# A change to a kernel

A Trainium2 kernel in raw Bass. Each change is traced through the code before it is run; then its result is given, and at the end why.

## The inputs

From the reference program:

~~~python
kernel_name = 'mk_vit_tower_d2_tok_img1024_r4_d17c4e'
~~~

The reference program's inputs, by name, type and shape:

~~~text
x: float32 [16, 3, 96, 96]
L0_tok_W: float32 [256, 768]
L0_tok_b: float32 [256]
L0_tok_cls_token: float32 [1, 1, 256]
L0_tok_pos_embed: float32 [1, 37, 256]
L0_attn_W_kv: float32 [256, 64]
L0_attn_g_kv: float32 [64]
L0_attn_W_kdec: float32 [64, 256]
L0_attn_W_vdec: float32 [64, 256]
L0_attn_W_q: float32 [256, 128]
L0_attn_W_qdec: float32 [128, 256]
L0_attn_W_krope: float32 [256, 512]
L0_attn_W_qrope: float32 [128, 512]
L0_attn_W_o: float32 [256, 256]
L0_ffn_shared_up: float32 [1, 256, 1024]
L0_ffn_shared_down: float32 [1, 1024, 256]
L0_ffn_routed_up: float32 [8, 256, 1024]
L0_ffn_routed_down: float32 [8, 1024, 256]
L0_ffn_router_w: float32 [256, 8]
L1_attn_w_in: float32 [256, 256]
L1_attn_w_x: float32 [256, 96]
L1_attn_w_dt: float32 [64, 256]
L1_attn_b_dt: float32 [256]
L1_attn_A_log: float32 [256, 16]
L1_attn_Dp: float32 [256]
L1_ffn_gate_weight: float32 [64, 256]
L1_ffn_e_bias: float32 [64]
L1_ffn_w1: float32 [64, 128, 256]
L1_ffn_w2: float32 [64, 256, 128]
L1_ffn_w3: float32 [64, 128, 256]
L1_ffn_shared_gate: float32 [256, 256]
L1_ffn_shared_up: float32 [256, 256]
L1_ffn_shared_down: float32 [256, 256]
~~~

## The kernel

This version passes the check below. Parts that the changes do not touch are left out, as marked.

~~~python
from contextlib import ExitStack
import numpy as np
import concourse.bass as bass
from concourse import mybir
F32 = mybir.dt.float32
BF16 = mybir.dt.bfloat16
ALU = mybir.AluOpType
ACT = mybir.ActivationFunctionType
AX = mybir.AxisListType
P = 128
B = 16
T = 37
NT = B * T
NTILE = -(-NT // P)
ROWS = [min(P, NT - P * t) for t in range(NTILE)]
NPAD = NTILE * P
HALF = NT // 2
D = 256
# ... lines 19 to 21 left out
NH, HD, RD = 16, 16, 32
R_KV, R_Q = 64, 128
SCALE = float(HD + RD) ** -0.5
IMGS = 3
GR = IMGS * T
GROUPS = [(g * GR, min(GR, NT - g * GR)) for g in range(-(-NT // GR))]
NG = len(GROUPS)
MASKED = -1e30
PROBS = 4
# ... lines 31 to 45 left out
NS = 16
R_DT = 64
# ... lines 48 to 68 left out
N_AT, RANK_AT, COLS_AT, SUMS_AT = 500, 504, 0, 216
# ... lines 70 to 73 left out
def vit_tower(nc, A, out):
    ctx = ExitStack()
    with ctx:
# ... lines 77 to 80 left out
        PS = ctx.enter_context(nc.psum_tensor("PS", [P, 8, 512], F32))
# ... lines 82 to 90 left out
        identb = sb("identb", [P, P], BF16)
# ... lines 92 to 94 left out
        before = sb("before", [P, 8, 8])
# ... lines 96 to 100 left out
        wo = sb("wo", [P, 2, D])
        wvdec = sb("wvdec", [R_KV, D])
        w_in = sb("w_in", [P, 2, D])
        w_x = sb("w_x", [P, 2, R_DT + 2 * NS])
        w_dt = sb("w_dt", [R_DT, D])
        b_dt = sb("b_dt", [P, 2])
        w_inT = sb("w_inT", [P, 2, D])
        sel_f = sb("sel_f", [NS, 3, P])
        BC = 48
        dtlow_w = sb("dtlow_w", [R_DT, D])
        dt_w = sb("dt_w", [P, 2, D])
        bc_w = sb("bc_w", [P, 2, BC])
# ... lines 113 to 119 left out
        def views(*shapes):
            at, out_ = 0, []
# ... lines 122 to 139 left out
        (qk, vpad, OT, kvn, qc, wkac, rt) = views(
            (P, (2, 4, 2, NT)), (GR, (NG, NH, 32)), (P, (2, NT)), (R_KV, (NT,)), (P, (NT,)), (R_KV, (4, P)),
            (P, (2, 4, NT)))
        rope_at = SCR_ROPE
        prob = scratch[0:GR, rope_at:rope_at + PROBS * 8 * GR].rearrange("p (b h n) -> p b h n", b=PROBS, h=8)
# ... lines 145 to 157 left out
        mx = sb("mx", [GR, NH])
# ... lines 159 to 254 left out
        scan_in = sem("scan_in")
# ... lines 256 to 268 left out
        v_mm, v_ready, pool_zeroed = sem("v_mm"), sem("v_ready"), sem("pool_zeroed")
        s_mm, s_shift, max_ready = sem("s_mm"), sem("s_shift"), sem("max_ready")
        exp_ready, rope_add = sem("exp_ready"), sem("rope_add")
# ... lines 272 to 278 left out
        dve_zeroed = sem("dve_zeroed")
# ... lines 280 to 290 left out
        dtw_mm, dtw_ready = sem("dtw_mm"), sem("dtw_ready")
# ... lines 292 to 326 left out
        YT_PARTS = ((0, 3 * P), (3 * P, NT - 3 * P))
# ... lines 328 to 336 left out
        def out_bank(x, grp, last=False):
# ... lines 338 to 342 left out
        def loop_end(eng, at):
            return eng.value_load(lists[0:1, at:at + 1], min_val=1, max_val=LOOPS_MAX)
        def loop_ends(eng):
            return [loop_end(eng, at) for at in (LA_AT, LB_AT, LC_AT, LM_AT)]
        def store_rows(eng, t, both):
# ... lines 348 to 351 left out
            eng.dma_start(out[t * P:t * P + ROWS[t], :], h[0:ROWS[t], t, :]).then_inc(out_done, 16)
# ... lines 353 to 360 left out
        XT_BANK = (0, 2, 0, 3)
# ... lines 362 to 367 left out
        def _(sp):
# ... lines 369 to 374 left out
            for dst, name in ((wkv[:, :, :], "wkv"), (wq[:, :, :], "wq"), (g_kv[:, :], "g_kv"),
                              (wkac, "wkac"), (ropet[:, :, :], "ropet"), (wvdec[:, :], "wvdec"), (wo[:, :, :], "wo"),
                              (maskb[:, :, :], "maskb"), (identb[:, :], "identb")):
# ... lines 378 to 386 left out
            for dst, name in ((w_in[:, :, :], "w_in"), (w_x[:, :, :], "w_x"), (w_dt[:, :], "w_dt"),
                              (b_dt[:, :], "b_dt"), (a_log[:, :, :], "a_log"), (d_p[:, :], "d_p"),
                              (sel[:, :, :], "sel"), (w_inT[:, :, :], "w_inT"), (sel_f[:, :, :], "sel_f")):
                sp.dma_start(dst, A[name]).then_inc(scan_in, 16)
# ... lines 391 to 403 left out
            for t in range(NTILE):
                xn_landed(sp, 1, t)
                sp.dma_start(xrow[t * P:t * P + ROWS[t], :], xn[0:ROWS[t], t, :]).then_inc(xg_in, 16)
# ... lines 407 to 438 left out
            for n in range(2, NS):
# ... lines 440 to 444 left out
            for t in range(NTILE):
                xn_landed(sp, 3, t)
                sp.dma_start(xg[t * P:t * P + ROWS[t], 0:D], xn[0:ROWS[t], t, :]).then_inc(xg_in, 16)
# ... lines 448 to 467 left out
            sp.dma_start(xg[4 * P:NT, D:XGW], gates1[0:ROWS[4], 4, :]).then_inc(xg_in, 16)
            def load_experts(i, at, items):
                for s in range(SLOTS1):
                    x = i * 2 + (4 + s)
                    e = load_up(bass.ds(at(i, s), 1), x, s)
# ... lines 473 to 483 left out
            for q in range(2):
                sp.wait_ge(acc_done[q], both * 32 + 16 * ZEROED)
                sp.dma_start(acc_sb[:, q, 0:4, :], acc[q][0:4 * P, :].rearrange("(t p) d -> p t d", p=P)).then_inc(acc_in[q], 16)
                sp.dma_start(acc_sb[0:ROWS[4], q, 4, :], acc[q][4 * P:NT, :]).then_inc(acc_in[q], 16)
            for t in (4, 0, 2):
                store_rows(sp, t, both)
# ... lines 490 to 495 stand in the diff
        def _(pool):
            nc.gpsimd.memset(vpad[:, :, :, :], 0.0).then_inc(pool_zeroed, 1)
            nc.gpsimd.memset(zeros[:, :], 0.0).then_inc(pool_zeroed, 1)
            for k in range(7):
# ... lines 500 to 502 left out
                nc.gpsimd.tensor_tensor(qk[:, u % 2, m, 0, :], r[:, 0, :], r[:, 1, :], ALU.subtract)
                nc.gpsimd.tensor_tensor(qk[:, u % 2, m, 1, :], r[:, 2, :], r[:, 3, :], ALU.add).then_inc(rope_done, 1)
            for u in range(2 * NG):
# ... lines 506 to 508 left out
                nc.gpsimd.tensor_tensor(prob[0:rows, u % PROBS, :, 0:rows], prob[0:rows, u % PROBS, :, 0:rows],
# ... lines 510 to 527 left out
            for t in range(NTILE):
                for k in range(K0):
                    nc.gpsimd.indirect_dma_start(
                        rows_by_expert, bass.IndirectOffsetOnAxis(ap=slots[0:ROWS[t], k, t:t + 1], axis=0),
                        xn[0:ROWS[t], t, :], None).then_inc(sorted_out, 16)
# ... lines 533 to 540 left out
            def fetch(k):
                for t in range(NTILE):
                    nc.gpsimd.indirect_dma_start(
                        yg[0:ROWS[t], k, t, :], None, rows_by_expert,
                        bass.IndirectOffsetOnAxis(ap=slots[0:ROWS[t], k, t:t + 1], axis=0)).then_inc(yg_in[k][t], 16)
# ... lines 546 to 560 left out
            nc.gpsimd.tensor_tensor(rest[32:32 + NS, :], inpT, inp3[0:NS, :], ALU.subtract).then_inc(inp_rest, 1)
            pool.wait_ge(inp_part, 2)
            nc.gpsimd.tensor_tensor(rest[64:64 + NS, :], rest[32:32 + NS, :], inp3[32:32 + NS, :], ALU.subtract).then_inc(inp_rest, 1)
            pool.wait_ge(inp_rest, 2)
            for n in range(NS - 1):
# ... lines 566 to 607 left out
            nc.gpsimd.tensor_tensor(h[0:ROWS[4], 4, :], h[0:ROWS[4], 4, :], acc_sb[0:ROWS[4], 1, 4, :], ALU.add).then_inc(last_added, 1)
        @block.scalar
        def _(act):
            steps = [0]
            def link(ins):
                steps[0] += 1
                ins.then_inc(act_step, 1)
                act.wait_ge(act_step, steps[0])
            def layernorm(l):
# ... lines 617 to 626 left out
                nc.scalar.copy(xT[:, 1, a * P:b * P], PS[:, XT_BANK[l] + 1, 0:(b - a) * P]).then_inc(xT_hi, 1)
# ... lines 628 to 636 left out
                nc.scalar.activation(kvrow[:, t, :], PS[:, KV_BANK[t], 0:R_KV], ACT.Copy,
                                     scale=rrms[:, t:t + 1]).then_inc(kvrow_kvn_ready, 1)
            act.wait_ge(kvq_mm, NTILE + 2)
            nc.scalar.activation(kvn, PS[0:R_KV, 4:6, :].rearrange("p b n -> p (b n)")[:, 0:NT], ACT.Copy,
# ... lines 641 to 647 stand in the diff
                return last
            def keep_v(i):
                act.wait_ge(v_mm, i + 1)
                if i < NG // 2 - 1:
                    v_of(i, 2 * i, 2, GR).then_inc(v_ready, 1)
                else:
                    v_of(i, 2 * i, 1, GR)
                    v_of(i, 2 * i + 1, 1, GROUPS[-1][1]).then_inc(v_ready, 1)
            keep_v(0)
            def exps_of_heads(g):
                rows = GROUPS[g][1]
                if 2 * g >= PROBS:
                    act.wait_ge(pt_mm, 2 * (2 * g - PROBS) + 2)
                    act.wait_ge(p_ready, 2 * (g - 2) + 1)
                for j in range(2):
# ... lines 663 to 669 stand in the diff
            def exps(u):
                rows = GROUPS[u // 2][1]
                p = prob[0:rows, u % PROBS, :, 0:rows]
                act.wait_ge(s_shift, u // 2 + 1)
                nc.scalar.activation(p, p, ACT.Exp).then_inc(exp_ready, 1)
            def keep_transposed(u, qs=(0, 1)):
# ... lines 676 to 679 left out
                for q in qs:
                    k = 2 * u + q
                    act.wait_ge(pt_mm, k + 1)
                    nc.scalar.copy(probT[0:rows, u % 4, 4 * q:4 * q + 4, 0:rows],
                                   PS[0:rows, 4 + k % 2, 0:4 * GR].rearrange("p (c n) -> p c n", c=4)[:, :, 0:rows]).then_inc(pt_ready[q], 1)
            def keep_output(g):
                c0, rows = GROUPS[g]
                act.wait_ge(pv_mm, g + 1)
                nc.scalar.copy(OT[:, :, c0:c0 + rows],
                               PS[:, 7, 0:2 * GR].rearrange("p (m n) -> p m n", m=2)[:, :, 0:rows]).then_inc(o_ready, 1)
            for g in range(NG):
                exps_of_heads(g)
# ... lines 692 to 702 stand in the diff
            keep_output(NG - 2)
            keep_transposed(2 * NG - 1, (0,))
            keep_output(NG - 1)
# ... lines 706 to 711 stand in the diff
                nc.scalar.activation(hT0[:, f, :].rearrange("p (b n) -> p b n", b=2),
                                     PS[:, 2 * z:2 * z + 2, 0:HALF], ACT.Gelu).then_inc(gelu_done, 1)
            act.wait_ge(items_ready, 2)
# ... lines 715 to 720 left out
                        nc.scalar.activation(hTi[:, 2 * z:2 * z + 2, s * TS:s * TS + width],
                                             PS[:, z, 0:2 * width].rearrange("p (f n) -> p f n", f=2), ACT.Gelu).then_inc(gelu_done, 1)
            with act.Fori(0, big) as i:
# ... lines 724 to 729 stand in the diff
            nc.scalar.activation(a_neg[:, :, :], a_log[:, :, :], ACT.Exp).then_inc(a_exp, 1)
            for n in range(2):
                for c in range(2):
# ... lines 733 to 736 left out
                    nc.scalar.activation(spa[:, c, half(n)], spa[:, c, half(n)], ACT.Exp, scale=-1.0).then_inc(spexp_ready, 1)
# ... lines 738 to 742 left out
            for n in range(NS):
                for c in range(2):
# ... lines 745 to 749 left out
                    nc.scalar.activation(barA[:, k % BA, :].rearrange("p (b t) -> p b t", b=B)[:, :, 1:T],
                                         dt[:, c, :].rearrange("p (b t) -> p b t", b=B)[:, :, 1:T], ACT.Exp,
                                         scale=a_neg[:, c, n:n + 1]).then_inc(barA_ready, 1)
                    if k == 0:
                        act.wait_ge(bc_mm, 1)
                        for m in range(2):
                            nc.scalar.copy(bT[32 * m:32 * m + NS, 0:HALF], PS[64 * m:64 * m + NS, 4 + m, 0:HALF]).then_inc(b_c_ready, 1)
                if n == 0:
                    for m in range(2):
                        nc.scalar.copy(cT[:, half(m)], PS[64 * m + 32:64 * m + 32 + NS, 4 + m, 0:HALF]).then_inc(b_c_ready, 1)
                    act.wait_ge(inp_ready, 2)
                    nc.scalar.copy(inp3[0:NS, :], inpT).then_inc(inp_part, 1)
                if n == 1:
                    act.wait_ge(inp_rest, 1)
                    nc.scalar.copy(inp3[32:32 + NS, :], rest[32:32 + NS, :]).then_inc(inp_part, 1)
                if n == 2:
                    act.wait_ge(inp_rest, 2)
                    nc.scalar.copy(inp3[64:64 + NS, :], rest[64:64 + NS, :]).then_inc(inp_part, 1)
            nc.scalar.activation(rms[:, :], ssq[:, :], ACT.Sqrt, bias=RMS_EPS, scale=1.0 / R_KV)
            act.wait_ge(yT_mm, PATCHED + 1)
            for p, (c0, width) in enumerate(YT_PARTS):
                nc.scalar.copy(du[:, 0, c0:c0 + width], PS[:, 4 + p, 0:width]).then_inc(lower_kept, 1)
            act.wait_ge(yT_mm, PATCHED + 2)
            nc.scalar.copy(du[:, 1, 0:YT_PARTS[0][1]], PS[:, 6, 0:YT_PARTS[0][1]]).then_inc(upper_kept[0], 1)
            layernorm(3)
            nc.scalar.activation(rms[:, :], ssq[:, :], ACT.Sigmoid)
            for p, (a, b) in enumerate(ROUTER_PARTS):
                n, rows = ((2, P), (1, ROWS[4]))[p]
                act.wait_ge(xn_ready, 3 * 3 + 2 + p)
                nc.scalar.copy(h[0:rows, 4 * p:4 * p + n, :].rearrange("p t d -> p (t d)"),
# ... lines 780 to 783 left out
            def silu_part(x, part, bank, n, c0, width):
                act.wait_ge(gu_mm, x * 2 + n)
                return nc.scalar.activation(silu_g[:, part, 0:width], PS[:, bank, 0:width], ACT.Silu)
            def silu_of(x, halves=(0, 1), parts=PARTS1):
                for n in halves:
                    c0, width = parts[n]
                    silu_part(x, n, 2 * n, n + 1, c0, width).then_inc(silu_ready, 1)
            def silu_of_first(x, s):
                silu_part(x, s, 2 * s, 2, 0, FIRST).then_inc(silu_ready, 2)
            def keep_items(hh, q):
                act.wait_ge(t_mm, hh * 2 + (q + 1))
                nc.scalar.copy(xeT1[:, q, :], PS[:, 6 + q, 0:2 * MC]).then_inc(xeT1_ready, 1)
# ... lines 796 to 833 left out
        def _(dve):
# ... lines 835 to 840 left out
            def link(ins):
                step(ins)
                settle()
# ... lines 844 to 879 left out
            def rank_of(score):
# ... lines 881 to 889 left out
                link(nc.vector.tensor_reduce(rank[:, :, :], cmp_gt[:, :, :, :], AX.X, ALU.add))
            nc.vector.memset(zerosb[:, :], 0.0).then_inc(dve_zeroed, 1)
            nc.vector.memset(bc_w[:, :, :], 0.0).then_inc(dve_zeroed, 1)
# ... lines 893 to 895 left out
            for t in range(NTILE):
                step(nc.vector.tensor_tensor(h[0:ROWS[t], t, :], pos_rows[0:ROWS[t], t, :], cls_rows[0:ROWS[t], t, :], ALU.add))
            settle()
            def add_embedding(t):
                dve.wait_ge(embed_mm, t + 1)
                link(nc.vector.tensor_tensor(h[0:ROWS[t], t, :], PS[0:ROWS[t], t, 0:D], h[0:ROWS[t], t, :], ALU.add))
# ... lines 902 to 907 left out
            step(nc.vector.memset(mx[:, :], 0.0))
# ... lines 909 to 916 left out
            def rope_product(k, j, bank, tab):
                return nc.vector.tensor_tensor(
                    rope_buffer(k)[:, j, :].rearrange("p (n b t) -> p n b t", n=2, t=T),
                    PS[:, bank:bank + 2, 0:HALF].rearrange("p n (b t) -> p n b t", t=T),
                    (ropet if k % 4 >= 2 else ropeq)[:, tab, :].unsqueeze(1).unsqueeze(1).broadcast_to([P, 2, 8, T]), ALU.mult)
            for unit in range(4):
                for part in range(3):
                    tile = 3 * unit + part
                    bank = 2 * (tile % 4)
                    dve.wait_ge(rope_mm, tile + 1)
                    if part == 0:
                        for odd in range(2):
# ... lines 929 to 931 left out
                            rope_product(k, 1, bank, 2 + odd)
                            last = rope_product(k, 2, bank, 4 + odd)
                    else:
                        odd = part - 1
                        rope_product(2 * unit + odd, 0, bank, odd)
                        last = rope_product(2 * unit + odd, 3, bank, 2 + odd)
                    last.then_inc(rope_read, 1)
            dve.wait_ge(rope_read, 12)
# ... lines 940 to 960 stand in the diff
                rows = GROUPS[g][1]
                rs = rsum[0:rows, g % 2, 8 * x:8 * x + 8]
                dve.wait_ge(exp_ready, 3 * g + 2 + x)
                if x:
                    if g >= 2:
                        dve.wait_ge(p_ready, u - 3)
                    link(nc.vector.tensor_reduce(rs, prob[0:rows, u % PROBS, :, 0:rows], AX.X, ALU.add))
                nc.vector.reciprocal(rs, rs).then_inc(sums_ready, 1)
            def add_attention(t):
                dve.wait_ge(wo_mm, t + 1)
                nc.vector.tensor_tensor(h[0:ROWS[t], t, :], PS[0:ROWS[t], WO_BANK[t], 0:D], h[0:ROWS[t], t, :],
# ... lines 972 to 991 stand in the diff
                if g >= 2:
                    dve.wait_ge(pv_mm, g - 1)
                dve.wait_ge(pt_mm, 2 * u + 2)
                nc.vector.tensor_copy(probT[0:rows, u % 4, 4:8, 0:rows],
                                      PS[0:rows, 5, 0:4 * GR].rearrange("p (c n) -> p c n", c=4)[:, :, 0:rows]).then_inc(pt_ready[1], 1)
            for g in range(NG):
                shift_scores(g)
# ... lines 999 to 1005 stand in the diff
            keep_transposed(2 * NG - 1)
            for t in range(NG - 4, NTILE - 1):
                add_attention(t)
# ... lines 1009 to 1013 left out
            link(nc.vector.tensor_reduce(r5[:, :], logits, AX.X, ALU.max))
            nc.vector.tensor_tensor(lg0[:, :, :], logits, over_e(r5), ALU.subtract).then_inc(route0_step, 1)
            dve.wait_ge(r0_exp, 1)
            link(nc.vector.tensor_reduce(r5[:, :], lg0[:, :, :], AX.X, ALU.add))
# ... lines 1018 to 1046 left out
            step(nc.vector.tensor_reduce(counts[:, 0:2], place2[:, :, :], AX.X, ALU.add))
# ... lines 1048 to 1061 left out
            link(nc.vector.tensor_reduce(slot_in[:, :, :], in_reach[:, :, :, :], AX.X, ALU.add))
# ... lines 1063 to 1069 left out
            def rows_of_slots(s):
                dve.wait_ge(route0_mm, 3 + s)
                link(nc.vector.tensor_reduce(found0[:, s, :], PS[0:HS, 7, 128 + 4 * s:132 + 4 * s].rearrange("p (j c) -> p j c", j=2),
                                             AX.X, ALU.add))
# ... lines 1074 to 1079 left out
            link(nc.vector.tensor_reduce(item_e[:, 0:SLOTS0], item_cmp[:, 0:SLOTS0, :], AX.X, ALU.add))
# ... lines 1081 to 1090 left out
            link(nc.vector.tensor_reduce(item_e[:, :], item_cmp[:, :, :], AX.X, ALU.add))
# ... lines 1092 to 1099 left out
            link(nc.vector.tensor_reduce(counts[:, 0:1], last_first[:, :], AX.X, ALU.max))
            link(nc.vector.tensor_scalar(cmp_items[:, :, :], place[0:1, 0:ITEMS0].rearrange("p (i s) -> p s i", s=SLOTS0),
                                         counts[:, 0:1], None, ALU.is_le))
            link(nc.vector.tensor_reduce(before_last_f[:, :], cmp_items[:, :, :], AX.X, ALU.add))
            nc.vector.tensor_copy(items[:, BEFORE_LAST:BEFORE_LAST + SLOTS0], before_last_f[:, :]).then_inc(tail_ready, 1)
            for k in range(K0):
# ... lines 1106 to 1108 left out
                link(nc.vector.tensor_reduce(gate_k[:, k, :], rank[:, :, :], AX.X, ALU.add))
# ... lines 1110 to 1117 left out
            for grp, tiles in enumerate(EARLY):
                dve.wait_ge(y_mm, grp + 1)
                for t in tiles:
                    last = nc.vector.tensor_tensor(h[0:ROWS[t], t, :], PS[0:ROWS[t], 4 + grp, (t % 2) * D:(t % 2 + 1) * D],
                                                   h[0:ROWS[t], t, :], ALU.add)
# ... lines 1123 to 1140 left out
            def add_late(t):
                dve.wait_ge(late_mm, t - LATE[0] + 1)
                step(nc.vector.tensor_tensor(h[0:ROWS[t], t, :], PS[0:ROWS[t], t - LATE[0], 0:D], h[0:ROWS[t], t, :], ALU.add))
                settle()
            def add_routed(k, t):
                dve.wait_ge(yg_in[k][t], 16)
                link(nc.vector.scalar_tensor_tensor(h[0:ROWS[t], t, :], yg[0:ROWS[t], k, t, :],
                                                    gate_k[0:ROWS[t], k, t:t + 1], h[0:ROWS[t], t, :],
# ... lines 1149 to 1193 left out
            for n in range(2):
                dve.wait_ge(b_c_ready, n + 1)
                dve.wait_ge(g_mm, n + 1)
                nc.vector.tensor_tensor(inpT[:, half(n)], PS[32 * n:32 * n + NS, 6 + n, 0:HALF], bT[32 * n:32 * n + NS, 0:HALF],
# ... lines 1198 to 1224 left out
            dve.wait_ge(scanned, 2 * NS)
            dve.wait_ge(upper_used, NS - 3)
# ... lines 1227 to 1229 left out
            c0, width = YT_PARTS[1]
            dve.wait_ge(yT_mm, PATCHED + 3)
            nc.vector.tensor_copy(du[:, 1, c0:c0 + width], PS[:, 7, 0:width]).then_inc(upper_kept[1], 1)
# ... lines 1233 to 1243 left out
            def hidden(x, slot, halves=(0, 1), parts=PARTS1):
                for n in halves:
                    c0, width = parts[n]
# ... lines 1247 to 1313 left out
            at = 0
# ... lines 1315 to 1326 left out
            at = SUMS_AT
            for k, n in enumerate((NDS // 2, NDM // 2, NDF // 2, NS1 // GROUP)):
                step(nc.vector.tensor_reduce(sums_f[:, k:k + 1], PS[0:1, 7, at:at + n], AX.X, ALU.add))
                at += n
# ... lines 1331 to 1344 left out
            link(nc.vector.tensor_reduce(r5[:, :], scores[:, :, :], AX.X, ALU.add))
# ... lines 1346 to 1361 left out
            def gate_of(at):
                col = dve.value_load(lists[0:1, at], min_val=0, max_val=NR1 + 1)
                return lambda t: gates1[0:ROWS[t], t, :][:, bass.ds(col, 1)]
            def match_items(at, hh):
                for q in range(2):
                    col = dve.value_load(lists[0:1, at(q)], min_val=0, max_val=NR1)
# ... lines 1368 to 1372 left out
            def rows_of_items(n, bank=5):
                dve.wait_ge(l_mm, n)
                got = PS[:, bank, 0:6].rearrange("p (q c) -> p q c", q=2)
                nc.vector.tensor_reduce(found[:, :], got[:, :, 0:2], AX.X, ALU.add).then_inc(row_steps, 1)
# ... lines 1377 to 1453 left out
            nc.vector.tensor_tensor(h[0:ROWS[4], 4, :], h[0:ROWS[4], 4, :], acc_sb[0:ROWS[4], 0, 4, :], ALU.add).then_inc(acc_added, 1)
# ... lines 1455 to 1460 left out
        def _(pe):
            mm = nc.tensor.matmul
            def keep_busy(bank, n):
                for _ in range(n):
                    mm(PS[:, bank, :], zerosb[:, 0:P], zerosb[:, :], start=True, stop=True)
            def transpose_xn(l, tiles, fill=0):
                for t in tiles:
                    xn_landed(pe, l, t)
                    for c in range(2):
                        bank, at = (XT_BANK[l] + c, t) if t < NTILE - 1 else (XT_BANK[l] + 2, c)
                        last = nc.tensor.transpose(PS[:, bank, at * P:(at + 1) * P],
                                                   xn[:, t, c * P:(c + 1) * P], ident[:, :])
                last.then_inc(xT_mm, 1)
                keep_busy(7, fill)
# ... lines 1475 to 1477 left out
            pe.wait_ge(dve_zeroed, 1)
            keep_busy(7, 7)
            def embed(k, t):
                return mm(PS[0:ROWS[t], t, 0:D], patches[:, k, t * P:t * P + ROWS[t]], wtok[:, k, :], start=k == 0, stop=k == KP - 1)
# ... lines 1482 to 1491 left out
            keep_busy(7, 16)
# ... lines 1493 to 1512 left out
            for u in range(4):
                p = u // 2
                for part in range(3):
                    tile = 3 * u + part
                    bank, m = 2 * (tile % 4), 2 * p + part - 1
# ... lines 1518 to 1521 left out
                    for n in range(2):
                        if u % 2 == 0:
                            last = mm(PS[:, bank + n, 0:HALF], wqa[:, m, :] if part else wqb[:, p, :], qc[:, half(n)], start=True, stop=True)
                        else:
                            for c in range(2):
                                last = mm(PS[:, bank + n, 0:HALF], wkar[:, c, m, :] if part else wkbr[:, c, p, :], xT[:, c, half(n)],
                                          start=c == 0, stop=part == 0 and c == 1)
# ... lines 1529 to 1554 stand in the diff
            pe.wait_ge(rope_read, 10)
            scores_start(0)
            for m in range(2):
                pe.wait_ge(rope_done, 3 + m)
                scores_of(0, m)
# ... lines 1560 to 1566 stand in the diff
            make_v(0)
            pe.wait_ge(rope_done, 7)
            scores_of(0, 2)
            pe.wait_ge(rope_add, 1)
# ... lines 1571 to 1574 left out
            def transpose_p(u):
                rows = GROUPS[u // 2][1]
                pe.wait_ge(p_ready, u + 1)
                for q in range(2):
# ... lines 1579 to 1581 left out
                    for y in range(4):
                        last = nc.tensor.transpose(PS[0:rows, 4 + k % 2, y * GR:y * GR + rows], prob[0:rows, u % PROBS, 4 * q + y, 0:rows],
                                                   ident[0:rows, 0:rows])
                    last.then_inc(pt_mm, 1)
            def times_v(g):
# ... lines 1587 to 1591 left out
                for m in range(4):
                    for j in range(4):
                        last = mm(PS[32 * j:32 * j + 32, 7, (m // 2) * GR:(m // 2) * GR + rows], vpad[0:rows, g, 4 * m + j, :],
                                  probT[0:rows, (2 * g + j // 2) % 4, 4 * (j % 2) + m, 0:rows], start=m % 2 == 0, stop=m % 2 == 1)
                last.then_inc(pv_mm, 1)
            def project_out(t):
                pe.wait_ge(o_ready, t + 2)
                if t < 3:
                    if t:
                        pe.wait_ge(h_attn, t)
                else:
                    pe.wait_ge(exp_ready, 3 * NG - 1)
                for m in range(2):
                    last = mm(PS[0:ROWS[t], WO_BANK[t], 0:D], OT[:, m, t * P:t * P + ROWS[t]], wo[:, m, :], start=m == 0, stop=m == 1)
# ... lines 1606 to 1633 stand in the diff
                    project_out(2)
                if g == 0:
                    pe.wait_ge(v_ready, 3)
                transpose_p(2 * g)
# ... lines 1638 to 1654 stand in the diff
            for t in range(NTILE):
                if t in (0, NTILE - 1):
                    need_xT(1, t // (NTILE - 1))
                for c in range(2):
# ... lines 1659 to 1696 left out
            for grp, tiles in enumerate(EARLY):
                pe.wait_ge(y_taken, grp + 1)
                for t in tiles:
                    for f in range(FT0):
# ... lines 1701 to 1706 left out
                        last = mm(PS[0:ROWS[t], 4 + grp, (t % 2) * D:(t % 2 + 1) * D],
                                  hT0[:, f, t * P:t * P + ROWS[t]], w0dn[:, SHARED, f, :], start=f == 0, stop=f == FT0 - 1)
# ... lines 1709 to 1737 left out
                                                       yT[:, c, j * HS:j * HS + n], ident[:, :])
                    last.then_inc(yback_mm, 1)
            with pe.Fori(0, big) as i:
# ... lines 1741 to 1746 stand in the diff
                    last = mm(PS[0:ROWS[t], t - LATE[0], 0:D], hT0[:, f, t * P:t * P + ROWS[t]], w0dn[:, SHARED, f, :],
                              start=f == 0, stop=f == FT0 - 1)
                last.then_inc(late_mm, 1)
            for t in range(1, NTILE):
                pe.wait_ge(yg_in[0][t], 16)
                keep_busy(7, 1)
            pe.wait_ge(dtw_ready, 3)
# ... lines 1754 to 1759 left out
            for n in range(2):
                if n:
                    need_xT(2, 1)
                for c in range(2):
                    if c and not n:
                        transpose_xn(2, (NTILE - 1,))
                    for k in range(2):
                        last = mm(PS[:, 4 + 2 * c + n, 0:HALF], dt_w[:, k, c * P:(c + 1) * P], xT[:, k, half(n)],
# ... lines 1768 to 1774 left out
            for k in range(2):
                for n in range(2):
                    last = mm(PS[64 * n:64 * n + BC, 4 + n, 0:HALF], bc_w[:, k, :], xT[:, k, half(n)], start=k == 0, stop=k == 1)
# ... lines 1778 to 1780 left out
            for k in range(2):
                if k:
                    pe.wait_ge(du_ready, 1)
                    keep_busy(0, 2)
                pe.wait_ge(dtu_ready, k + 1)
                for n in range(2):
                    last = mm(PS[32 * n:32 * n + NS, 6 + n, 0:HALF], a_neg[:, k, :], dtu[:, k, half(n)], start=k == 0, stop=k == 1)
                    if k:
                        last.then_inc(g_mm, 1)
            keep_busy(0, 3)
            def add_to_yT(src, c, parts=(0, 1), start=False):
                for p in parts:
                    c0, width = YT_PARTS[p]
                    last = mm(PS[:, 4 + 2 * c + p, 0:width], ident[:, :], src[:, c0:c0 + width], start=start, stop=True,
                              skip_group_check=True)
                return last
            def add_h(c):
                for p, tiles in enumerate(((0, 1, 2), (3, 4))):
                    for t in tiles:
                        at = t * P - YT_PARTS[p][0]
                        mm(PS[:, 4 + 2 * c + p, at:at + ROWS[t]], h[0:ROWS[t], t, c * P:(c + 1) * P], ident[0:ROWS[t], 0:ROWS[t]],
                           start=False, stop=True, skip_group_check=True)
            def y_rows(c, tiles):
                for t in tiles:
                    last = nc.tensor.transpose(PS[0:ROWS[t], t // 2, (t % 2) * D + c * P:(t % 2) * D + (c + 1) * P],
                                               du[:, c, t * P:t * P + ROWS[t]], ident[:, :])
                return last
            def broadcast(bank, row, n, done, row_of=sel):
                mm(PS[:, bank, 0:512], row_of[:, n, :], row[:, 0:512], start=True, stop=True)
                mm(PS[:, bank + 1, 0:NT - 512], row_of[:, n, :], row[:, 512:NT], start=True, stop=True).then_inc(done, 1)
# ... lines 1811 to 1820 left out
            keep_busy(7, 3)
            pe.wait_ge(du_ready, 3)
            broadcast(2, inpT, 1, ib_mm, sel_f)
            keep_busy(7, 2)
# ... lines 1825 to 1834 left out
            for n in range(4, NS):
# ... lines 1836 to 1839 left out
            for n in range(NS - 4, NS - 2):
                add_low(n)
                add_up(n)
            add_low(NS - 2)
            low_product(pe, NS - 1)
            add_to_yT(hc[:, (NS - 1) % 3, :], 0).then_inc(yT_mm, 1)
            add_up(NS - 2)
            for p in range(2):
                pe.wait_ge(hc_ready, NS - len(BY_POOL) + 1 + p)
                add_to_yT(hc[:, 3 + (NS - 1) % 3, :], 1, (p,)).then_inc(yT_mm, 1)
# ... lines 1850 to 1857 left out
            keep_busy(7, 13)
# ... lines 1859 to 1869 left out
            def expert_up_part(s, n, j, bank=None, done=1, parts=PARTS1, steps=(0, 1)):
                c0, width = parts[n]
                for c in steps:
                    w = (2 * j + c) * F1
                    last = mm(PS[:, (2 * n if bank is None else bank) + j, 0:width], w1s[:, s, w:w + F1], xT[:, c, c0:c0 + width],
# ... lines 1875 to 1881 left out
            def expert_down(s, x, grps=(0, 1, 2), first=False, last=False, groups=YG):
                for grp in grps:
# ... lines 1884 to 1889 left out
                    for t in tiles:
                        done = mm(PS[0:ROWS[t], out_bank(x, grp, last), (t % 2) * D:(t % 2 + 1) * D],
                                  hT1[:, s, t * P:t * P + ROWS[t]], w1s[:, s, 4 * F1:4 * F1 + D],
# ... lines 1893 to 1900 left out
            for bank in range(4, 7):
                mm(PS[:, bank, :], zerosb[:, 0:P], zerosb[:, :], start=True, stop=True, skip_group_check=True)
            keep_busy(7, 3)
# ... lines 1904 to 1916 left out
            at, begin = SUMS_AT, 0
            for n, w in ((NDS, 2), (NDM, 2), (NDF, 2), (NS1, GROUP)):
                last = mm(PS[0:1, 7, at:at + n // w], numbers[:, 2:3],
                          onehot[:, begin:begin + n].rearrange("p (i s) -> p i s", s=w)[:, :, 0], start=True, stop=True)
                at, begin = at + n // w, begin + n
# ... lines 1922 to 1940 left out
            def find_rows(x, n, bank=5):
                if bank == 5:
# ... lines 1943 to 2045 left out
    before = np.broadcast_to(np.tril(np.ones((8, 8), f), -1), (P, 8, 8))
# ... lines 2047 to 2077 left out
def kernel(**inputs):
    import concourse.bacc as bacc
    from concourse.bass_utils import run_bass_kernel_spmd
    I = {k: np.asarray(v) for k, v in inputs.items()}
# ... lines 2082 to 2087 left out
    at = np.minimum(np.arange(NPAD), NT - 1) % T
# ... lines 2089 to 2134 left out
~~~

## The check

Each version is built for the chip and then run in the instruction-level simulator with its race detector on. The run must end, and the outputs must be finite and agree with the reference within bounds. A version can fail by a data race, a semaphore race, a deadlock, NaN or inf, wrong values, a read of memory that it has not written, or a refusal by the build. The simulator fills memory that was never written with NaN and refuses most reads of bytes that still belong to an earlier tile.

## Change 1, to the kernel above

~~~diff
--- before.py
+++ after.py
@@ -490,6 +490,9 @@
             sp.wait_ge(out_done, 16 * NTILE)
         KV_BANK = (0, 6, 7, 5, 1)
         WO_BANK = (6, 6, 6, 0, 1)
+        V_BANK = (4, 5, 7)
+        def score_bank(g, j):
+            return 6 if j == 1 and g in (1, 3) else j
         def rope_buffer(k):
             return rt_c if k % 3 == 2 else rt[:, k % 3]
         @block.gpsimd
@@ -641,7 +644,7 @@
                                  scale=g_kv[:, 0:1]).then_inc(kvrow_kvn_ready, 1)
             act.wait_ge(pool_zeroed, 1)
             def v_of(i, g0, n, rows):
-                src = PS[0:rows, 4 + i, (g0 % 2) * D:(g0 % 2 + n) * D].rearrange("p (g q r j d) -> p r (g q) j d", g=n, q=2, r=2, j=4)
+                src = PS[0:rows, V_BANK[i], (g0 % 2) * D:(g0 % 2 + n) * D].rearrange("p (g q r j d) -> p r (g q) j d", g=n, q=2, r=2, j=4)
                 dst = vpad[0:rows, g0:g0 + n].rearrange("p g (q r j) c -> p r (g q) j c", q=2, r=2, j=4)
                 for r in range(2):
                     last = nc.scalar.copy(dst[:, r, :, :, HD * r:HD * (r + 1)], src[:, r])
@@ -663,7 +666,7 @@
                     act.wait_ge(max_ready, 2 * g + j + 1)
                     for i in range(4 * j, 4 * j + 4):
                         last = nc.scalar.activation(prob[0:rows, (2 * g) % PROBS, i, 0:rows],
-                                                    PS[0:rows, j, (i % 4) * GR:(i % 4) * GR + rows], ACT.Exp,
+                                                    PS[0:rows, score_bank(g, j), (i % 4) * GR:(i % 4) * GR + rows], ACT.Exp,
                                                     bias=mx[0:rows, i:i + 1],
                                                     accum_out=rsum[0:rows, g % 2, i:i + 1])
                     last.then_inc(exp_ready, 1)
@@ -692,11 +695,11 @@
                 if g == 0:
                     keep_v(1)
                     keep_v(2)
-                if g >= 2:
-                    keep_output(g - 2)
                 if g:
                     keep_transposed(2 * g - 1, (0,))
                 exps(2 * g + 1)
+                if g >= 2:
+                    keep_output(g - 2)
                 if g == NG - 1:
                     nc.scalar.activation(rms[:, :], ssq[:, :], ACT.Sqrt, bias=RMS_EPS, scale=1.0 / R_KV)
                 keep_transposed(2 * g)
@@ -706,6 +709,13 @@
             layernorm(1)
             act.wait_ge(route0_step, 1)
             nc.scalar.activation(lg0[:, :, :], lg0[:, :, :], ACT.Exp).then_inc(r0_exp, 1)
+            act.wait_ge(dtw_mm, 2)
+            act.wait_ge(dve_zeroed, 2)
+            nc.scalar.copy(dtlow_w[:, :], PS[0:R_DT, 5, 0:D]).then_inc(dtw_ready, 1)
+            for w in range(2):
+                last = nc.scalar.copy(bc_w[:, :, 32 * w:32 * w + NS],
+                                      PS[:, 5, D:D + 4 * NS].rearrange("p (k w n) -> p k w n", k=2, w=2)[:, :, w, :])
+            last.then_inc(dtw_ready, 1)
             for f in range(FT0):
                 z = f % 2
                 act.wait_ge(up_mm, f + 1)
@@ -724,6 +734,8 @@
                 gelus(i, TS)
             with act.Fori(big, iters0) as i:
                 gelus(i, TSS)
+            act.wait_ge(dtw_mm, 3)
+            nc.scalar.copy(dt_w[:, :, :].rearrange("p k n -> p (k n)"), PS[:, 5, :]).then_inc(dtw_ready, 1)
             nc.scalar.activation(rms[:, :], ssq[:, :], ACT.Sqrt, bias=RMS_EPS, scale=1.0 / R_KV)
             layernorm(2)
             act.wait_ge(scan_in, 9 * 16)
@@ -940,21 +952,22 @@
             r = rope_buffer(7)
             nc.vector.tensor_tensor(qk[:, 1, 3, 0, :], r[:, 0, :], r[:, 1, :], ALU.subtract)
             nc.vector.tensor_tensor(qk[:, 1, 3, 1, :], r[:, 2, :], r[:, 3, :], ALU.add).then_inc(rope_add, 1)
-            def banks_of(g, x):
+            def scores_in(g, a, b):
                 rows = GROUPS[g][1]
-                return PS[0:rows, 2 * x:2 * x + 2, 0:4 * GR].rearrange("p j (m n) -> p j m n", m=4)[:, :, :, 0:rows]
+                return PS[0:rows, a:b, 0:4 * GR].rearrange("p j (m n) -> p j m n", m=4)[:, :, :, 0:rows]
             def shift_scores(g):
                 rows = GROUPS[g][1]
                 u = 2 * g + 1
                 dve.wait_ge(s_mm, g + 1)
                 for j in range(2):
-                    nc.vector.tensor_reduce(mx[0:rows, 4 * j:4 * j + 4], banks_of(g, 0)[:, j], AX.X, ALU.max,
+                    bank = score_bank(g, j)
+                    nc.vector.tensor_reduce(mx[0:rows, 4 * j:4 * j + 4], scores_in(g, bank, bank + 1)[:, 0], AX.X, ALU.max,
                                             negate=True).then_inc(max_ready, 1)
                 m8 = mx[0:rows, 8:16].rearrange("p (j m) -> p j m", j=2)
-                link(nc.vector.tensor_reduce(m8, banks_of(g, 1), AX.X, ALU.max, negate=True))
+                link(nc.vector.tensor_reduce(m8, scores_in(g, 2, 4), AX.X, ALU.max, negate=True))
                 if u >= PROBS:
                     dve.wait_ge(pt_mm, 2 * (u - PROBS) + 2)
-                nc.vector.tensor_tensor(prob[0:rows, u % PROBS, :, 0:rows].rearrange("p (j m) n -> p j m n", j=2), banks_of(g, 1),
+                nc.vector.tensor_tensor(prob[0:rows, u % PROBS, :, 0:rows].rearrange("p (j m) n -> p j m n", j=2), scores_in(g, 2, 4),
                                         m8.unsqueeze(3).broadcast_to([rows, 2, 4, rows]), ALU.add).then_inc(s_shift, 1)
             def invert_sums(u):
                 g, x = divmod(u, 2)
@@ -972,20 +985,6 @@
                                         ALU.add).then_inc(h_attn, 1)
                 dve.wait_ge(h_attn, t + 1)
                 step(nc.vector.bn_stats(stats[:, t, :], h[:, t, :]))
-            def keep_scan_weights(g):
-                if g == 0:
-                    dve.wait_ge(dtw_mm, 1)
-                    nc.vector.tensor_copy(dtlow_w[:, :], PS[0:R_DT, 7, 0:D]).then_inc(dtw_ready, 1)
-                if g == 1:
-                    dve.wait_ge(dtw_mm, 2)
-                    dve.wait_ge(dve_zeroed, 2)
-                    for w in range(2):
-                        last = nc.vector.tensor_copy(bc_w[:, :, 32 * w:32 * w + NS],
-                                                     PS[:, 6, 0:4 * NS].rearrange("p (k w n) -> p k w n", k=2, w=2)[:, :, w, :])
-                    last.then_inc(dtw_ready, 1)
-                if g == 2:
-                    dve.wait_ge(dtw_mm, 3)
-                    nc.vector.tensor_copy(dt_w[:, :, :].rearrange("p k n -> p (k n)"), PS[:, 6, :]).then_inc(dtw_ready, 1)
             def keep_transposed(u):
                 g, x = divmod(u, 2)
                 rows = GROUPS[g][1]
@@ -999,7 +998,6 @@
                 if g:
                     keep_transposed(2 * g - 1)
                 invert_sums(2 * g)
-                keep_scan_weights(g)
                 if g >= 4:
                     add_attention(g - 4)
                 invert_sums(2 * g + 1)
@@ -1529,26 +1527,30 @@
                             if part:
                                 last = mm(PS[:, bank + n, 0:HALF], wkac[:, m, :], kvn[:, half(n)], start=False, stop=True)
                     last.then_inc(rope_mm, 1)
-            def scores_start(g, banks=(0, 1, 2, 3)):
+            def scores_start(g, quads=(0, 1, 2, 3)):
                 rows = GROUPS[g][1]
-                for j in banks:
-                    mm(PS[0:rows, j, 0:4 * GR].rearrange("p (m n) -> p m n", m=4)[:, :, 0:rows], identb[0:rows, 0:rows],
+                for j in quads:
+                    mm(PS[0:rows, score_bank(g, j), 0:4 * GR].rearrange("p (m n) -> p m n", m=4)[:, :, 0:rows], identb[0:rows, 0:rows],
                        maskb[0:rows, :, 0:rows], start=True, stop=False)
             def scores_of(g, m):
                 c0, rows = GROUPS[g]
                 for ab in range(2):
                     for j in range(4):
                         r = slice(32 * j, 32 * j + 32)
-                        last = mm(PS[0:rows, j, m * GR:m * GR + rows], qk[r, 0, m, ab, c0:c0 + rows], qk[r, 1, m, ab, c0:c0 + rows],
+                        last = mm(PS[0:rows, score_bank(g, j), m * GR:m * GR + rows], qk[r, 0, m, ab, c0:c0 + rows], qk[r, 1, m, ab, c0:c0 + rows],
                                   start=False, stop=m == 3 and ab == 1)
                 return last
             def next_scores(g):
+                other = score_bank(g, 1) != score_bank(g - 1, 1)
+                if other:
+                    scores_start(g, (1,))
                 pe.wait_ge(exp_ready, 3 * g - 2)
                 scores_start(g, (0,))
                 pe.wait_ge(s_shift, g)
                 scores_start(g, (2, 3))
-                pe.wait_ge(exp_ready, 3 * g - 1)
-                scores_start(g, (1,))
+                if not other:
+                    pe.wait_ge(exp_ready, 3 * g - 1)
+                    scores_start(g, (1,))
                 for m in range(4):
                     last = scores_of(g, m)
                 last.then_inc(s_mm, 1)
@@ -1560,7 +1562,7 @@
             def make_v(i):
                 for g in (2 * i, 2 * i + 1):
                     c0, rows = GROUPS[g]
-                    last = mm(PS[0:rows, 4 + i, (g % 2) * D:(g % 2 + 1) * D], kvn[:, c0:c0 + rows], wvdec[:, :],
+                    last = mm(PS[0:rows, V_BANK[i], (g % 2) * D:(g % 2 + 1) * D], kvn[:, c0:c0 + rows], wvdec[:, :],
                               start=True, stop=True)
                 last.then_inc(v_mm, 1)
             pe.wait_ge(rope_read, 11)
@@ -1606,28 +1608,21 @@
                 last.then_inc(wo_mm, 1)
             def scan_low_weights():
                 for e in range(2):
-                    last = mm(PS[0:R_DT, 7, 0:D], w_x[:, e, 0:R_DT], w_inT[:, e, :], start=e == 0, stop=e == 1)
+                    last = mm(PS[0:R_DT, 5, 0:D], w_x[:, e, 0:R_DT], w_inT[:, e, :], start=e == 0, stop=e == 1)
                 last.then_inc(dtw_mm, 1)
             def scan_bc_weights():
                 for k in range(2):
                     for e in range(2):
-                        last = mm(PS[:, 6, k * 2 * NS:(k + 1) * 2 * NS], w_inT[:, e, k * P:(k + 1) * P], w_x[:, e, R_DT:R_DT + 2 * NS],
+                        last = mm(PS[:, 5, D + k * 2 * NS:D + (k + 1) * 2 * NS], w_inT[:, e, k * P:(k + 1) * P], w_x[:, e, R_DT:R_DT + 2 * NS],
                                   start=e == 0, stop=e == 1)
                 last.then_inc(dtw_mm, 1)
             def scan_dt_weights():
                 pe.wait_ge(dtw_ready, 2)
                 for k in range(2):
-                    last = mm(PS[:, 6, k * D:(k + 1) * D], dtlow_w[:, k * P:(k + 1) * P], w_dt[:, :], start=True, stop=True)
+                    last = mm(PS[:, 5, k * D:(k + 1) * D], dtlow_w[:, k * P:(k + 1) * P], w_dt[:, :], start=True, stop=True)
                 last.then_inc(dtw_mm, 1)
-            keep_busy(7, 4)
-            pe.wait_ge(scan_in, 9 * 16)
-            scan_low_weights()
+            keep_busy(6, 5)
             for g in range(NG):
-                if g == 1:
-                    pe.wait_ge(dtw_ready, 1)
-                    keep_busy(7, 2)
-                if g == 2:
-                    scan_dt_weights()
                 if g + 1 < NG:
                     next_scores(g + 1)
                 else:
@@ -1638,17 +1633,16 @@
                 if g:
                     times_v(g - 1)
                 else:
-                    keep_busy(6, 2)
-                    scan_bc_weights()
+                    keep_busy(7, 4)
                 transpose_p(2 * g + 1)
-                if g == 2:
-                    pe.wait_ge(dtw_ready, 3)
                 if g in (3, 4):
                     project_out(g - 3)
             project_out(3)
             times_v(NG - 1)
             project_out(4)
-            keep_busy(7, 5)
+            pe.wait_ge(scan_in, 9 * 16)
+            scan_low_weights()
+            scan_bc_weights()
             transpose_xn(1, range(NTILE - 1), 1)
             transpose_xn(1, (NTILE - 1,), 2)
             pe.wait_ge(route_in, 11 * 16)
@@ -1741,6 +1735,7 @@
                 item_pair(i, TS)
             with pe.Fori(big, iters0) as i:
                 item_pair(i, TSS)
+            scan_dt_weights()
             pe.wait_ge(gelu_done, iters0 * (SLOTS0 * 4) + FT0)
             for t in LATE:
                 for f in range(FT0):
~~~

### Trace

1. Hunks, in order.
 - SP/pool preamble: adds `V_BANK = (4, 5, 7)` and `score_bank(g, j)`, which gives 6 for j=1 with g in (1, 3).
 - ACT `v_of` reads `V_BANK[i]`, and `exps_of_heads` reads `score_bank(g, j)`.
 - ACT loop: `keep_output(g - 2)` moves behind `keep_transposed(2g-1, (0,))` and `exps(2g+1)`.
 - ACT after `r0_exp`: waits `dtw_mm` 2 and `dve_zeroed` 2, copies bank 5 to `dtlow_w` and `bc_w`, `dtw_ready` +2.
 - ACT after the item loops: waits `dtw_mm` 3, copies bank 5 to `dt_w`, +1.
 - DVE: `scores_in` replaces `banks_of`; `keep_scan_weights` and its call go.
 - PE: `scores_start`, `scores_of`, `next_scores` and `make_v` take the new banks. The scan weight products go to bank 5, low and bc after `project_out(4)`, dt after `item_pair`. The `keep_busy` calls change, and the `dtw_ready` waits leave the loop.

2. Constants: NT=592, GR=111, NG=6, and the last group has 37 rows. `v_ready` receives one increment for each of i=0, 1, 2, so the PE wait for 3 is met.

3. Is V(2) in bank 7 safe? Rope tile 11 used bank 2*(11%4)=6, so banks 6 and 7. DVE does `dve.wait_ge(rope_read, 12)` before `rope_add`, and PE waits `rope_add` 1. The exact position of `make_v(2)` is left out, but the old bank 6 and the new bank 7 belong to the same rope tile, so the same condition frees both. Writers of bank 7 before `keep_v(2)` has read: the pre-loop filler is now `keep_busy(6, 5)`, and `keep_busy(7, 4)` stands after `pe.wait_ge(v_ready, 3)`. That wait closes it.

4. Score banks, by hand.
 - next_scores(1): banks 6 against 1, `other` true, bank 6 is written with no wait. Its last earlier users are PE filler and the rope reads finished before `rope_add`. V is no longer there.
 - next_scores(2): bank 1 is written with no wait. It held g=0, read by ACT up to `exp_ready` 2. Has PE seen that? In iteration 0 `transpose_p(0)` waits `p_ready` 1, which follows `sums_ready` from `invert_sums(0)`, which waits `exp_ready` 3*0+2=2. The Pool's own wait on the sums is left out, but its multiply needs them.
 - next_scores(3): bank 6 held g=1, and `transpose_p(2)` in iteration 1 covers `exp_ready` 5.
 - next_scores(4): bank 1 held g=2, and `transpose_p(4)` covers 8.
 - next_scores(5): banks 1 and 1, `other` false, PE waits 3*5-1=14, which is `exps_of_heads(4)` j=1.
 The DVE reads of these banks come before `max_ready`, hence before those exps.

5. The skipped wait `exp_ready` 3g-1 also reached DVE through `s_mm`. Can `shift_scores(g)` overwrite `mx[4:8]` while ACT still uses it as bias for g-1? DVE itself ran `invert_sums(2g-2)` in its previous trip, waiting 3(g-1)+2 = 3g-1. For g=2 that is 5, the second head half of g=1. The overwrite is ordered.

6. Row tiles: `scores_of` issues r=32j from four row groups. The PSUM page in the Trainium skill says different row tiles may not access one bank at the same time. The banks are 0, 6, 2, 3 or 0, 1, 2, 3, all distinct. Each j begins with its own `start=True` mask matmul in the same bank, so the accumulation bits are set up.

7. Bank 6 against `project_out(0)` (WO_BANK 6) in iteration 3: scores of g=3 are last read at `exp_ready` 11. `transpose_p(6)` earlier in that trip implies `invert_sums(6)`, which waits 11. Later scores (g=4, 5) use bank 1. `project_out(4)` on bank 1 follows the `exp_ready` 17 wait of t=3 and 4.

8. Does the moved `keep_output` deadlock?
 - PE iteration 5 begins with `project_out(2)`, waiting `o_ready` 4 and `h_attn` 2.
 - `keep_output(3)` now stands behind `exps_of_heads(5)` (`pt_mm` 14, `p_ready` 7), `keep_transposed(9, (0,))` (`pt_mm` 19, and PE has given 20 by iteration 4) and `exps(11)` (`s_shift` 6).
 - `shift_scores(5)` needs `s_mm` 6 from PE iteration 4 and `pt_mm` 16. All exist.
 - `h_attn` 2 comes from `add_attention(1)`, needing `wo_mm` 2 from the end of iteration 4. That `project_out(1)` needs `o_ready` 3, from `keep_output(2)` behind `exps(9)` with `s_shift` 5, which DVE gives at the start of its iteration 4.
 - Iteration 3 is alike: `project_out(0)` needs `o_ready` 2, behind `exps(7)` with `s_shift` 4. No cycle.

9. The move also changes what ACT knows before writing `probT`. `keep_transposed(2g-1)` reuses the slot of 2g-5, consumed by `times_v(g-3)`, so `pv_mm` g-2. The previous trip's `keep_output(g-3)` waited g-2. `keep_transposed(2g)` needs g-1, and `keep_output(g-2)` still stands before it. Covered even without the left-out lines.

10. Scan products in bank 5.
 - The last transposes there are read by ACT and DVE under `pt_ready`. `times_v(5)` needs that `probT` data and runs before the low product; its exact waits are left out.
 - Low writes columns 0..255 on 64 partitions. bc writes 256..319, and its `start=True` clears bits of the bank but not data, with the low group already complete.
 - ACT waits `dtw_mm` 2, so it reads after both. The view [P, 2, 16] matches `bc_w[:, :, 32w:32w+16]`, and `dve_zeroed` 2 orders the memset before it. The copies are fp32 from PSUM to SBUF, legal on ScalarE.
 - `transpose_xn(1)` uses banks 2, 3, 4, and 7 for its filler; the shared up products use 0 to 3.

11. Can EARLY's `4 + grp`, bank 5 if there is a grp 1, hit the ACT read? Those matmuls need `hT0` for every f, so all gelus, which stand behind the new copies on ACT. Ordered. The banks of the router products (1659 to 1696) are left out. The logits are consumed on DVE before `route0_step` 1, which ACT has waited for.

12. `scan_dt_weights` waits `dtw_ready` 2, both from ACT before the gelus, then writes bank 5. ACT waits `dtw_mm` 3 and gives `dtw_ready` 3, which PE awaits before the layer-2 dt products in bank 4+2c+n. Counts are 3 and 3, with no cycle, since ACT's item gelus need only earlier PE work. Whether DVE has finished any EARLY reads and any item reads of bank 5 depends on `item_pair`, left out. It exchanges data with DVE every trip, and DVE's EARLY adds are printed ahead of the late ones, so order is likely but not shown.

13. Removed blocks: with `keep_scan_weights` gone, no printed DVE wait refers to `dtw_mm`. Banks 6 and 7 lose those readers, so the dropped PE waits guard nothing. `scan_in` 144 is still awaited before `w_x` and `w_inT` are read.

14. Weighing: no printed line fails. The riskiest new access whose guard is printed is the unwaited `scores_start(g, (1,))`, closed by `pe.wait_ge(p_ready, u + 1)` through `invert_sums`. The remaining doubt is bank 5 across the left-out router and `item_pair` lines, where a data race would be the form. The forecast is a pass.

Verdict before the run: it passes the check (chance of passing: 80 in 100).

### Result

The version passed the check. It also gave the right result on a Trainium2 chip.

## Why change 1 passed

A near version failed with a data race:

~~~text
PsumBankConflict: PSUM bank conflict (core 0): PE WRITE(PS) and the earlier DVE READ(PS) both use PSUM bank 7, partitions 0-31, and nothing orders them: the earlier instruction is DVE instruction #86 and engine PE is only synchronized with DVE instructions through #84.
Prior Instruction I-2418 : DVE TensorCopy out=[dt.float32@bc_w_set+32:[[96, 128], [48, 2], [1, 16]]] in=[dt.float32@PS_set+3856:[[4096, 128], [32, 2], [1, 16]]]  update:S[dtw_ready]++1
[cut]
~~~

From that version to this one (the hunks that bear on the fault; 6 others are left out):

~~~diff
--- before.py
+++ after.py
@@ -710,4 +710,11 @@
             act.wait_ge(route0_step, 1)
             nc.scalar.activation(lg0[:, :, :], lg0[:, :, :], ACT.Exp).then_inc(r0_exp, 1)
+            act.wait_ge(dtw_mm, 2)
+            act.wait_ge(dve_zeroed, 2)
+            nc.scalar.copy(dtlow_w[:, :], PS[0:R_DT, 5, 0:D]).then_inc(dtw_ready, 1)
+            for w in range(2):
+                last = nc.scalar.copy(bc_w[:, :, 32 * w:32 * w + NS],
+                                      PS[:, 5, D:D + 4 * NS].rearrange("p (k w n) -> p k w n", k=2, w=2)[:, :, w, :])
+            last.then_inc(dtw_ready, 1)
             for f in range(FT0):
                 z = f % 2
@@ -973,23 +982,8 @@
             def add_attention(t):
                 dve.wait_ge(wo_mm, t + 1)
-                bank, at = WO_AT[t]
-                nc.vector.tensor_tensor(h[0:ROWS[t], t, :], PS[0:ROWS[t], bank, at:at + D], h[0:ROWS[t], t, :],
+                nc.vector.tensor_tensor(h[0:ROWS[t], t, :], PS[0:ROWS[t], WO_BANK[t], 0:D], h[0:ROWS[t], t, :],
                                         ALU.add).then_inc(h_attn, 1)
                 dve.wait_ge(h_attn, t + 1)
                 step(nc.vector.bn_stats(stats[:, t, :], h[:, t, :]))
-            def keep_scan_weights(g):
-                if g == 0:
-                    dve.wait_ge(dtw_mm, 1)
-                    nc.vector.tensor_copy(dtlow_w[:, :], PS[0:R_DT, 4, 0:D]).then_inc(dtw_ready, 1)
-                if g == 1:
-                    dve.wait_ge(dtw_mm, 2)
-                    dve.wait_ge(dve_zeroed, 2)
-                    for w in range(2):
-                        last = nc.vector.tensor_copy(bc_w[:, :, 32 * w:32 * w + NS],
-                                                     PS[:, 7, D:D + 4 * NS].rearrange("p (k w n) -> p k w n", k=2, w=2)[:, :, w, :])
-                    last.then_inc(dtw_ready, 1)
-                if g in (2, 3):
-                    dve.wait_ge(dtw_mm, g + 1)
-                    nc.vector.tensor_copy(dt_w[:, g - 2, :], PS[:, 7, D:2 * D]).then_inc(dtw_ready, 1)
             def keep_transposed(u):
                 g, x = divmod(u, 2)
@@ -1005,5 +999,4 @@
                     keep_transposed(2 * g - 1)
                 invert_sums(2 * g)
-                keep_scan_weights(g)
                 if g >= 4:
                     add_attention(g - 4)
@@ -1611,30 +1605,23 @@
                     pe.wait_ge(exp_ready, 3 * NG - 1)
                 for m in range(2):
-                    bank, at = WO_AT[t]
-                    last = mm(PS[0:ROWS[t], bank, at:at + D], OT[:, m, t * P:t * P + ROWS[t]], wo[:, m, :], start=m == 0, stop=m == 1)
+                    last = mm(PS[0:ROWS[t], WO_BANK[t], 0:D], OT[:, m, t * P:t * P + ROWS[t]], wo[:, m, :], start=m == 0, stop=m == 1)
                 last.then_inc(wo_mm, 1)
             def scan_low_weights():
                 for e in range(2):
-                    last = mm(PS[0:R_DT, 4, 0:D], w_x[:, e, 0:R_DT], w_inT[:, e, :], start=e == 0, stop=e == 1)
+                    last = mm(PS[0:R_DT, 5, 0:D], w_x[:, e, 0:R_DT], w_inT[:, e, :], start=e == 0, stop=e == 1)
                 last.then_inc(dtw_mm, 1)
             def scan_bc_weights():
                 for k in range(2):
                     for e in range(2):
-                        last = mm(PS[:, 7, D + k * 2 * NS:D + (k + 1) * 2 * NS], w_inT[:, e, k * P:(k + 1) * P], w_x[:, e, R_DT:R_DT + 2 * NS],
+                        last = mm(PS[:, 5, D + k * 2 * NS:D + (k + 1) * 2 * NS], w_inT[:, e, k * P:(k + 1) * P], w_x[:, e, R_DT:R_DT + 2 * NS],
                                   start=e == 0, stop=e == 1)
                 last.then_inc(dtw_mm, 1)
-            def scan_dt_weights(k):
-                pe.wait_ge(dtw_ready, 2 + k)
-                mm(PS[:, 7, D:2 * D], dtlow_w[:, k * P:(k + 1) * P], w_dt[:, :], start=True, stop=True).then_inc(dtw_mm, 1)
-            pe.wait_ge(v_ready, 1)
-            keep_busy(4, 4)
-            pe.wait_ge(scan_in, 9 * 16)
-            scan_low_weights()
+            def scan_dt_weights():
+                pe.wait_ge(dtw_ready, 2)
+                for k in range(2):
+                    last = mm(PS[:, 5, k * D:(k + 1) * D], dtlow_w[:, k * P:(k + 1) * P], w_dt[:, :], start=True, stop=True)
+                last.then_inc(dtw_mm, 1)
+            keep_busy(6, 5)
             for g in range(NG):
-                if g == 1:
-                    pe.wait_ge(exp_ready, 2)
-                    keep_busy(1, 2)
-                if g in (2, 3):
-                    scan_dt_weights(g - 2)
                 if g + 1 < NG:
                     next_scores(g + 1)
@@ -1643,14 +1630,10 @@
                 if g == 0:
                     pe.wait_ge(v_ready, 3)
-                    pe.wait_ge(dtw_ready, 1)
                 transpose_p(2 * g)
                 if g:
                     times_v(g - 1)
                 else:
-                    keep_busy(7, 2)
-                    scan_bc_weights()
+                    keep_busy(7, 4)
                 transpose_p(2 * g + 1)
-                if g == 3:
-                    pe.wait_ge(dtw_ready, 4)
                 if g in (3, 4):
                     project_out(g - 3)
@@ -1658,5 +1641,7 @@
             times_v(NG - 1)
             project_out(4)
-            keep_busy(6, 5)
+            pe.wait_ge(scan_in, 9 * 16)
+            scan_low_weights()
+            scan_bc_weights()
             transpose_xn(1, range(NTILE - 1), 1)
             transpose_xn(1, (NTILE - 1,), 2)
~~~

The easiest place to break is a scan-weight product read by one engine while PE reuses its bank. The products are now made after the attention loop, in bank 5. ACT reads the low and bc products after `act.wait_ge(dtw_mm, 2)` and the dt product after `act.wait_ge(dtw_mm, 3)`. `pe.wait_ge(dtw_ready, 2)` in `scan_dt_weights` holds back the dt product's write, and `pe.wait_ge(dtw_ready, 3)` holds back the layer-2 products. Inside the loop bank 7 carries only V(2), filler and `times_v`, and `pe.wait_ge(v_ready, 3)` stands before `keep_busy(7, 4)`.

The near version put the bc product at `PS[:, 7, D + ...]` and copied it on DVE in `keep_scan_weights(1)`, after `invert_sums(2)`. Offset 3856 is 7*512 + 256 + 16, the w=1 copy. PE's trip 1 waited only for `p_ready` 3 in `transpose_p(2)`, which reaches back to that reciprocal (likely #84), and then ran `times_v(0)` into bank 7, likely the named write. The next `dtw_ready` wait came in trip 2.

Its columns, 0 to 221, miss the copy's. The rule is by bank and quadrant, from the message and the PSUM page of the Trainium skill. In the original kernel the bc product sat in bank 6, apart from `times_v`.

The trace in hindsight. The forecast was right. Steps 10 to 13 decided it: the moved products have ordered readers, and the removed `dtw_ready` waits leave no reader behind. Step 4 closed the other new access, the unwaited score bank; its values 2, 5, 8 and 14 recount correctly. Steps 3, 4, 10, 11 and 12 rested partly on left-out lines: the place of `make_v(2)`, the Pool's wait on the sums, the waits of `times_v`, the router banks and `item_pair`. Step 12 called that order "likely but not shown"; the pass settles that the checker found no conflict there on the simulated input, and the chip run gave the right result. The trace ranked the score bank as riskiest, while the near version failed over the scan weights.

To carry over. When a side product shares a PSUM bank with a loop's output, even at other columns, check that the next PE write to that bank waits for the copy that reads it, not merely for an earlier instruction on the reader's engine.
